# A change to a kernel

A Trainium2 kernel in raw Bass. Each change is traced through the code before it is run; then its result is given, and at the end why.

## The inputs

The reference program's inputs, by name, type and shape:

~~~text
x: float32 [8, 256, 256]
ctx_1024: float32 [8, 256, 256]
g_xattn: float32 [2]
g_ffn: float32 [2]
L0_ffn_gate_w: float32 [32, 256]
L0_ffn_gate_bias: float32 [32]
L0_ffn_w_gate: float32 [32, 128, 256]
L0_ffn_w_up: float32 [32, 128, 256]
L0_ffn_w_down: float32 [32, 256, 128]
L0_ffn_sh_gate: float32 [256, 256]
L0_ffn_sh_up: float32 [256, 256]
L0_ffn_sh_down: float32 [256, 256]
L1_xattn_Wq: float32 [256, 256]
L1_xattn_bq: float32 [256]
L1_xattn_Wk: float32 [256, 256]
L1_xattn_bk: float32 [256]
L1_xattn_Wv: float32 [256, 256]
L1_xattn_bv: float32 [256]
L1_xattn_Wo: float32 [256, 256]
L1_xattn_bo: float32 [256]
L1_ffn_gate_w: float32 [2, 256]
L1_ffn_w1: float32 [2, 256, 1024]
L1_ffn_b1: float32 [2, 1024]
L1_ffn_w2: float32 [2, 1024, 256]
L1_ffn_b2: float32 [2, 256]
L1_ffn_sw1: float32 [256, 1024]
L1_ffn_sb1: float32 [1024]
L1_ffn_sw2: float32 [1024, 256]
L1_ffn_sb2: float32 [256]
~~~

## The kernel

This version passes the check below. Parts that the changes do not touch are left out, as marked.

~~~python
from contextlib import ExitStack
import concourse.bass as bass
from concourse import mybir
F32 = mybir.dt.float32
F16 = mybir.dt.float16
BF16 = mybir.dt.bfloat16
ALU = mybir.AluOpType
ACT = mybir.ActivationFunctionType
AX = mybir.AxisListType
ds = bass.ds
P = 128
B, S, D = 8, 256, 256
TOK = B * S
NT = TOK // P
KC = D // P
CH = 512
NC = TOK // CH
CT = CH // P
E, INNER, GROUPS, TOP_GROUPS, TOP_K = 32, 128, 8, 4, 8
PER_GROUP = E // GROUPS
SHARED = 2
NE = E + SHARED
# ... lines 23 to 33 left out
WS = 64.0
EPS = 1e-5
# ... lines 36 to 39 left out
R_BV = R_BIAS + E
R_BO = R_BV + D
R_B2 = R_BO + D
ROWS = R_B2 + SOURCES * D
C_BQ, C_BK, C_B1 = 0, 4, 8
C_GW = C_B1 + BLOCKS
C_GD = C_GW + KC * E
COLS = C_GD + KC * 2
class Count:
    def __init__(self, engine, sem):
        self.engine, self.sem, self.at = engine, sem, 0
    def inc(self, ins):
        ins.then_inc(self.sem, 1)
        self.at = self.at + 1
        return ins
    def wait(self):
        self.engine.wait_ge(self.sem, self.at)
def since(engine, sem, count):
    if not isinstance(count, int) or count > 0:
        engine.wait_ge(sem, count)
def flat(t):
    return t[:, :, :].rearrange("p a n -> p (a n)")
def one(a):
    return a.rearrange("p a n -> p (a n)")
def two_layers(nc, x, ctx_in, ctxT_in, wexp, wrest, rows_in, cols_in, out):
    st = ExitStack()
    with st:
        def sb(name, shape, dt=F32):
            return st.enter_context(nc.sbuf_tensor(name, shape, dt))
        def sem(name):
            return st.enter_context(nc.semaphore(name))
        PAIRS = NE // 2
        UNITS = 2 * NC
        LAST = PAIRS - 1
        X = sb("X", [P, NT, D])
        TM = sb("TM", [P, NT, D])
        rows = sb("rows", [P, ROWS])
        cols = sb("cols", [P, COLS])
        tg = sb("tg", [P, 4])
        tgw = sb("tgw", [P, 4])
        ident = sb("ident", [P, D])
# ... lines 81 to 84 left out
        halfs = sb("halfs", [P, NT])
        stats = sb("stats", [P, NT, 6])
        mean = sb("mean", [P, NT])
        veps = sb("veps", [P, NT])
        rstd = sb("rstd", [P, NT])
        tA = sb("tA", [P, NT])
        tB = sb("tB", [P, NT])
        tC = sb("tC", [P, NT])
        rt = sb("rt", [P, NT])
        xm = sb("xm", [P, 2, D])
        hT_hi = sb("hT_hi", [P, KC, TOK], F16)
        hT_lo = sb("hT_lo", [P, KC, TOK], F16)
        uT_hi = sb("uT_hi", [P, KC, TOK], F16)
        uT_lo = sb("uT_lo", [P, KC, TOK], F16)
# ... lines 99 to 102 left out
        stage = sb("stage", [P, 4, D])
# ... lines 104 to 110 left out
        prod = sb("prod", [P, 2, CH])
        H_hi = sb("H_hi", [P, 4, CH], F16)
        H_lo = sb("H_lo", [P, 4, CH], F16)
# ... lines 114 to 117 left out
        slot4 = sb("slot4", [P, 4])
        waiter = sb("waiter", [P, 1])
        slotm = sb("slotm", [P, 1])
        bq4 = sb("bq4", [P, 4])
        bkc = sb("bkc", [P, 4])
        qa = sb("qa", [P, 2, 4 * S], F16)
        tgb = sb("tgb", [P, 2, D])
# ... lines 125 to 127 left out
        gd = sb("gd", [P, KC])
        gd_hi = sb("gd_hi", [P, KC, P], F16)
        gd_lo = sb("gd_lo", [P, KC, P], F16)
# ... lines 131 to 158 left out
        ps = st.enter_context(nc.psum_tensor("ps", [P, 8, 512], F32))
# ... lines 160 to 162 left out
        ident_ready, consts_ready, att_consts = sem("ident_ready"), sem("consts_ready"), sem("att_consts")
        pool_step, dve_step = sem("pool_step"), sem("dve_step")
        tanh_ready, decay_ready, squares_ready = sem("tanh_ready"), sem("decay_ready"), sem("squares_ready")
        scan_done, veps_ready, rstd_ready = sem("scan_done"), sem("veps_ready"), sem("rstd_ready")
        logits_done, gate_tanh_done, gw_split = sem("logits_done"), sem("gate_tanh_done"), sem("gw_split")
        router_done, weight_ready, x_out = sem("router_done"), sem("weight_ready"), sem("x_out")
        class Turn:
            def __init__(self, name):
                self.rows_ready = sem(name + "_rows_ready")
                self.turned = sem(name + "_turned")
                self.hi_done = sem(name + "_hi_done")
                self.lo_done = sem(name + "_lo_done")
        turns = [Turn(f"turn{n}") for n in range(3)]
# ... lines 176 to 178 left out
        pc_loaded, pc_hi_done, pc_split = sem("pc_loaded"), sem("pc_hi_done"), sem("pc_split")
        gate_up_done, silu_done, prod_done = sem("gate_up_done"), sem("silu_done"), sem("prod_done")
# ... lines 181 to 187 stand in the diff
        q_ready, k_ready, v_ready = sem("q_ready"), sem("k_ready"), sem("v_ready")
        rows_done, max_done = sem("rows_done"), sem("max_done")
        nm_turned, nm_ready = sem("nm_turned"), sem("nm_ready")
        sT_done, exp_done, masked = sem("sT_done"), sem("exp_done"), sem("masked")
        p_hi_done, p_split, av_done, av_read = sem("p_hi_done"), sem("p_split"), sem("av_done"), sem("av_read")
        cx_ready, cx_turned, c_hi_done, c_split = sem("cx_ready"), sem("cx_turned"), sem("c_hi_done"), sem("c_split")
        o_done, x_added = sem("o_done"), sem("x_added")
        gd_ready, diff_done, mask_ready, sources_ready = \
            sem("gd_ready"), sem("diff_done"), sem("mask_ready"), sem("sources_ready")
        h_done, relu_done, h_hi_done, h_split = sem("h_done"), sem("relu_done"), sem("h_hi_done"), sem("h_split")
# ... lines 198 to 203 stand in the diff
            return isinstance(i, int) and i == LAST
        def last_chunk(c):
            return isinstance(c, int) and c == NC - 1
# ... lines 207 to 212 left out
        def _(sp):
            sp.dma_start(rows[:, :], rows_in.broadcast_to([P, ROWS])).then_inc(rows_loaded, 16)
            for q in range(4):
                sp.dma_start(X[:, 4 * q:4 * q + 4, :], x[:, 4 * q:4 * q + 4, :]).then_inc(x_in[q], 16)
            for q in range(4):
                sp.dma_start(TM[:, 4 * q:4 * q + 4, :], ctx_in[:, 4 * q:4 * q + 4, :]).then_inc(ctx_loaded[q], 16)
            sp.dma_start(cols[:, :], cols_in).then_inc(cols_loaded, 16)
# ... lines 220 to 222 left out
            sp.wait_ge(scan_done, B)
            sp.dma_start(flat(TM), ctxT_in).then_inc(ctxT_loaded, 16)
# ... lines 225 to 243 left out
            for c in range(NC):
                sp.wait_ge(y_added, Y_AHEAD + c + 1)
                sp.dma_start(out[:, CT * c:CT * c + CT, :], X[:, CT * c:CT * c + CT, :]).then_inc(x_out, 16)
            sp.wait_ge(x_out, 16 * NC)
        @block.gpsimd
        def _(pool):
# ... lines 250 to 255 left out
            nc.gpsimd.memset(halfs[:, :], -0.5)
            step.inc(nc.gpsimd.memset(lower[:, :, :], 1.0))
            step.wait()
            nc.gpsimd.affine_select(out=lower[:, :, :], in_=lower[:, :, :], pattern=[[1, GROUPS], [-1, GROUPS]],
# ... lines 260 to 273 stand in the diff
            step.inc(nc.gpsimd.memset(headsel[:, :, :], 1.0))
            step.inc(nc.gpsimd.memset(slot4[:, :], 1.0))
# ... lines 276 to 289 left out
            step.inc(nc.gpsimd.affine_select(out=slot4[:, :], in_=slot4[:, :], pattern=[[-32, 4]], base=-16,
                                             channel_multiplier=1, compare_op=ALU.is_ge, fill=0.0))
# ... lines 292 to 309 stand in the diff
                nc.gpsimd.tensor_tensor(waiter[:, :], halfs[:, 0:1], halfs[:, 0:1], ALU.add)
                def cut(a, size, base, sign):
# ... lines 312 to 317 left out
                cut(SPAN + P, WINDOW, 0, 1).then_inc(masked, 1)
            def keys_lo(b, par):
                pool.wait_ge(kh_done, b + 1)
                nc.gpsimd.tensor_tensor(kl[par], tk, kh[par], ALU.subtract).then_inc(k_ready, 1)
            def values_lo(b, par):
# ... lines 323 to 345 stand in the diff
            nc.scalar.activation(tg[:, :], rows[:, R_G:R_G + 4], ACT.Tanh).then_inc(tanh_ready, 1)
            for q in range(4):
                act.wait_ge(ctx_loaded[q], 16)
                nc.scalar.activation(TM[:, 4 * q:4 * q + 4, :], TM[:, 4 * q:4 * q + 4, :], ACT.Square)\
                    .then_inc(squares_ready, 1)
            act.wait_ge(cols_loaded, 16)
            nc.scalar.activation(gw_hi[:, :], cols[:, C_GW:C_GW + KC * E], ACT.Copy, scale=WS).then_inc(gw_split, 1)
            def weights_hi(k, n):
                act.wait_ge(ew_loaded[k], 16 * n + 16)
# ... lines 355 to 367 stand in the diff
                for u in range(UNITS):
                    n = i * UNITS + u
                    act.wait_ge(gate_up_done, n + 1)
                    since(act, prod_done, n - 1)
                    nc.scalar.activation(act_s[:, u % 2, :], ps[:, u % 2, :], ACT.Silu, scale=1.0 / WS)\
                        .then_inc(silu_done, 1)
                    if u == 1:
                        weights_hi(1, i)
                    if u == 3 and last_pair(i):
                        act.wait_ge(ctxT_loaded, 16)
                        nc.scalar.activation(flat(uT_hi), flat(TM), ACT.Copy).then_inc(ctx_hi_done, 1)
                    if u == 3 and not last_pair(i):
                        act.wait_ge(pc_loaded, 16 * i + 16)
                        nc.scalar.activation(wr_hi[:, ds(i * PW, PW)], pc_raw[:, :], ACT.Copy, scale=WS)\
                            .then_inc(pc_hi_done, 1)
                    if u == 5 and not last_pair(i):
                        weights_hi(0, i + 1)
            silu_pair(0)
# ... lines 386 to 392 stand in the diff
                for g in range(4):
                    last = nc.scalar.activation(tq[:, g * D:g * D + D], ps[:, g // 2, (g % 2) * D:(g % 2) * D + D],
                                                ACT.Identity, bias=bq4[:, g:g + 1], scale=0.25 / WS)
                last.then_inc(tq_done, 1)
                act.wait_ge(tq_done, b + 1)
                nc.scalar.activation(qh, tq, ACT.Copy).then_inc(qh_done, 1)
# ... lines 399 to 406 left out
                nc.scalar.activation(kh[par], tk, ACT.Copy).then_inc(kh_done, 1)
# ... lines 408 to 411 left out
            def probabilities_hi(b, n):
                act.wait_ge(masked, MASKED_AHEAD + 8 * b + n + 1)
                since(act, av_done, 8 * b + n - 3)
                nc.scalar.activation(P_hi[:, n % 4, :, :], PT[:, n % 4, :, :], ACT.Copy).then_inc(p_hi_done, 1)
            def attend(b, par):
                for n in range(8):
                    act.wait_ge(sT_done, 8 * b + n + 1)
                    since(act, p_split, 8 * b + n - 3)
                    nc.scalar.activation(PT[:, n % 4, :, :], ps[:, 0:2, 0:2 * SPAN], ACT.Exp).then_inc(exp_done, 1)
                    if n >= 1:
                        probabilities_hi(b, n - 1)
                    if n == 2 and later(b):
                        context_hi(b - 1)
# ... lines 425 to 448 stand in the diff
            dve.sem_inc(h_split, SPLIT_AHEAD)
# ... lines 450 to 453 left out
            nc.vector.tensor_tensor_scan(decay[:, :], dec[:, :], ident[:, :], 0.0, ALU.mult, ALU.add)\
                .then_inc(decay_ready, 1)
            dve.wait_ge(tanh_ready, 1)
            step.inc(nc.vector.tensor_scalar(tgw[:, :], tg[:, :], 1.0 / WS, None, ALU.mult))
# ... lines 458 to 474 stand in the diff
                    last = tile_stats(t)
            step.inc(last)
            step.wait()
            moments()
            dve.wait_ge(rstd_ready, 1)
# ... lines 480 to 500 left out
            step.at = base + 3 * B
            step.wait()
            moments()
# ... lines 504 to 526 stand in the diff
                .then_inc(weight_ready, 1)
# ... lines 528 to 602 left out
            def weights_lo(k, n):
                dve.wait_ge(ew_hi_done[k], n + 1)
                nc.vector.scalar_tensor_tensor(ew_lo[:, k, :], ew_raw[:, k, :], WS, ew_hi[:, k, :], ALU.mult,
                                               ALU.subtract).then_inc(ew_split[k], 1)
            def gated(n, u):
                dve.wait_ge(silu_done, n + 1)
                since(dve, H_lo_done, n - 1)
                nc.vector.scalar_tensor_tensor(prod[:, u % 2, :], ps[:, 2 + u % 2, :], 1.0 / WS, act_s[:, u % 2, :],
                                               ALU.mult, ALU.mult).then_inc(prod_done, 1)
                dve.wait_ge(prod_done, n + 1)
                since(dve, down_done, n - 3)
                nc.vector.tensor_copy(H_hi[:, u % 4, :], prod[:, u % 2, :]).then_inc(H_hi_done, 1)
            def add_down(i, u):
                dve.wait_ge(down_done, i * UNITS + u + 1)
                e = 2 * i + u // NC
                for t in range(CT):
                    tile = (u % NC) * CT + t
                    of = weight[:, e, tile:tile + 1] if isinstance(i, int) else weight[:, ds(e, 1), tile]
                    last = nc.vector.scalar_tensor_tensor(
                        X[:, tile, :], ps[:, 4 + 2 * (u % 2) + t // 2, (t % 2) * D:(t % 2) * D + D], of,
                        X[:, tile, :], ALU.mult, ALU.add)
                last.then_inc(added, 1)
            def chunk_stats(u):
                dve.wait_ge(added, LAST * UNITS + u + 1)
# ... lines 627 to 632 stand in the diff
                        gated(i * UNITS + u + 2, u + 2)
                    add_down(i, u)
                    if u == 0:
# ... lines 636 to 645 stand in the diff
                                                       wr_hi[:, ds(i * PW, PW)], ALU.mult, ALU.subtract)\
# ... lines 647 to 654 stand in the diff
            dve.wait_ge(weight_ready, 1)
            pair(0)
# ... lines 657 to 692 stand in the diff
                nc.vector.scalar_tensor_tensor(qs, qh, slotm[:, 0:1], tq, ALU.mult, ALU.add).then_inc(q_ready, 1)
# ... lines 694 to 701 left out
            def maxima(b, n):
                qt, gp, jp = n // 4, (n // 2) % 2, n % 2
                dve.wait_ge(rows_done, 8 * b + n + 1)
                a = rows_bank(b, n)
                o = nm[:, qt, gp * 8 + jp * 4:gp * 8 + jp * 4 + 4].rearrange("p (j g) -> p j g", j=2)
                nc.vector.tensor_reduce(o, ps[:, a:a + 2, 0:2 * SPAN].rearrange("p a (g q) -> p a g q", g=2),
                                        AX.X, ALU.max, negate=True).then_inc(max_done, 1)
            def context_lo(b):
                dve.wait_ge(c_hi_done, b + 1)
                nc.vector.tensor_tensor(cT_lo, ps[:, 5, :].rearrange("p (k n) -> p k n", k=KC), cT_hi,
# ... lines 712 to 717 stand in the diff
            def batch_stats(b):
                dve.wait_ge(x_added, b + 1)
# ... lines 720 to 743 left out
            def attend(b, par):
                for n in range(8):
                    if n >= 2:
                        probabilities_lo(b, n - 2)
                    if n == 7:
                        half_context(b, 0)
                    if within(b + 1):
                        maxima(b + 1, n)
                    if n == 2 and later(b):
                        context_lo(b - 1)
                    if n == 4 and later(b):
                        add_attention(b - 1)
                probabilities_lo(b, 6)
                if within(b + 1):
                    turn_maxima(b + 1)
                probabilities_lo(b, 7)
                if within(b + 2):
                    split_queries(b + 2)
                if later(b):
                    batch_stats(b - 1)
                half_context(b, 1)
# ... lines 765 to 778 stand in the diff
                for par in (1, 0):
# ... lines 780 to 794 stand in the diff
                    dve.wait_ge(diff_done, c + 1)
                    nc.vector.tensor_scalar(second_mask, ps[:, 2, :], 0.0, None, ALU.is_gt).then_inc(mask_ready, 1)
                    dve.wait_ge(mask_ready, c + 1)
                if n in (1, 2):
                    mine, of = ((s1_hi, hT_hi), (s1_lo, hT_lo))[n - 1]
                    nc.vector.tensor_tensor(mine, of[:, :, cc], second_mask.unsqueeze(1).broadcast_to([P, KC, CH]),
                                            ALU.mult).then_inc(sources_ready, 1)
                if n in (3, 4):
# ... lines 803 to 810 stand in the diff
                    dve.wait_ge(d_done, D_AHEAD + n - 3)
                    nc.vector.tensor_copy(H_hi[:, u % 4, :], act_s[:, u % 2, :]).then_inc(h_hi_done, 1)
                    dve.wait_ge(h_hi_done, n + 1)
# ... lines 814 to 825 stand in the diff
            def three(o, a_hi, a_lo, b_hi, b_lo, start, stop, **kw):
# ... lines 827 to 830 left out
            for q in range(4):
                pe.wait_ge(squares_ready, q + 1)
                with pe.Fori(2 * q, 2 * q + 2) as b:
                    sq = [one(TM[:, ds(2 * b + h, 1), :]) for h in range(2)]
                    o = [one(ps[:, ds(b, 1), h * D:h * D + D]) for h in range(2)]
# ... lines 836 to 851 stand in the diff
                    pe.wait_ge(turns[0].lo_done, t // 2 + 1)
                c = slice(t * P, t * P + P)
# ... lines 854 to 858 left out
            def gate_up(i, u):
                buf = (u // NC) % 2
                c = slice((u % NC) * CH, (u % NC) * CH + CH)
                if u % NC == 0:
                    pe.wait_ge(ew_split[buf], i + 1 + u // UNITS)
# ... lines 864 to 870 left out
            def down(i, u):
                buf = u // NC
                n = i * UNITS + u
                pe.wait_ge(H_lo_done, n + 1)
# ... lines 875 to 881 left out
            def pair(i):
# ... lines 883 to 888 stand in the diff
            pe.wait_ge(gate_tanh_done, 1)
            pair(0)
# ... lines 891 to 900 stand in the diff
                        w = slice(at + k * QD + g * P, at + k * QD + g * P + P)
                        last = three(ps[:, bank + g // 2, (g % 2) * D:(g % 2) * D + D], wr_hi[:, w], wr_lo[:, w],
                                     hi[:, k, ds(b * S, S)], lo[:, k, ds(b * S, S)], k == 0, k == KC - 1)
# ... lines 904 to 920 left out
            def score_rows(b, par, n):
# ... lines 922 to 928 stand in the diff
                    j = 2 * jp + jj
                    bank = rows_bank(b, n) + jj
                    sl = slice(32 * j, 32 * j + 32)
                    nc.tensor.matmul(ps[:, bank, 0:2 * SPAN], identb[:, :], maskb[:, qt, :], start=True,
                                     stop=False, skip_group_check=True)
                    for gg in range(2):
                        last = nc.tensor.matmul(
                            ps[:, bank, gg * SPAN:gg * SPAN + SPAN],
                            by_group(qs)[sl, 2 * gp + gg, qt * P:qt * P + P],
                            by_group(kh[par])[sl, 2 * gp + gg, qt * WINDOW:qt * WINDOW + SPAN],
                            start=False, stop=(gg == 1), skip_group_check=True)
                last.then_inc(rows_done, 1)
            def score_columns(b, par, n):
# ... lines 942 to 944 left out
                else:
                    pe.wait_ge(exp_done, 8 * b + n)
                for jj in range(2):
                    j = 2 * jp + jj
                    bank = jj
# ... lines 950 to 978 left out
            def turn_context(b):
                pe.wait_ge(cx_ready, 2 * b + 2)
                for k in range(KC):
                    for qt in range(2):
                        last = nc.tensor.transpose(ps[:, 5, k * 2 * P + qt * P:k * 2 * P + qt * P + P],
                                                   cx[:, qt, k * P:k * P + P], ident[:, 0:P])
                last.then_inc(cx_turned, 1)
            def project_out(b):
                pe.wait_ge(c_split, b + 1)
                if within(b + 2):
                    pe.wait_ge(v_ready, b + 3)
                else:
                    pe.wait_ge(v_ready, B)
                    pe.wait_ge(x_added, b)
                for qt in range(2):
                    for k in range(KC):
                        w = slice(A_O + k * D, A_O + k * D + D)
                        c = slice(qt * P, qt * P + P)
                        last = three(ps[:, 4, qt * D:qt * D + D], cT_hi[:, k, c], cT_lo[:, k, c], wr_hi[:, w],
                                     wr_lo[:, w], k == 0, k == KC - 1)
                last.then_inc(o_done, 1)
# ... lines 1000 to 1005 left out
            def attend(b, par):
                pe.wait_ge(nm_ready, b + 1)
                pe.wait_ge(alone_loaded, 64 * b + 64)
                pe.wait_ge(k_ready, b + 1)
                for n in range(8):
                    score_columns(b, par, n)
                    if within(b + 1):
                        score_rows(b + 1, 1 - par, n)
                    if n == 1 and later(b):
                        turn_context(b - 1)
                    if n == 3 and later(b):
                        project_out(b - 1)
                    if n == 3:
                        pe.wait_ge(v_ready, b + 1)
                    if 3 <= n < 7:
                        values(b, par, n - 3)
                values(b, par, 4)
                if within(b + 2):
                    pe.wait_ge(exp_done, 8 * b + 8)
                    project_queries(b + 2)
                values(b, par, 5)
                if within(b + 1):
                    turn_maxima(b + 1)
                if within(b + 2):
                    project_keys(b + 2)
                values(b, par, 6)
# ... lines 1032 to 1058 stand in the diff
                for k in range(KC):
                    last = three(ps[:, 2, :], gd_hi[:, k, :], gd_lo[:, k, :], hT_hi[:, k, cc], hT_lo[:, k, cc],
# ... lines 1061 to 1085 left out
            def chunk(c):
                for u in range(BLOCKS):
                    if u + 2 < BLOCKS:
# ... lines 1089 to 1100 stand in the diff
def _layout(a):
    import numpy as np
# ... lines 1103 to 1109 left out
    for s in range(SHARED):
        cut = slice(s * P, s * P + P)
# ... lines 1112 to 1127 left out
    rows = c(np.concatenate([a["g_xattn"], a["g_ffn"], a["L0_ffn_gate_bias"], a["L1_xattn_bv"], a["L1_xattn_bo"],
                             a["L1_ffn_sb2"], a["L1_ffn_b2"][0], a["L1_ffn_b2"][1]]).reshape(1, -1))
    b1 = np.concatenate([a["L1_ffn_sb1"], a["L1_ffn_b1"].reshape(-1)]).reshape(BLOCKS, P).T
    cols = c(np.concatenate([a["L1_xattn_bq"][twice].reshape(4, P).T, a["L1_xattn_bk"][twice].reshape(4, P).T, b1,
# ... lines 1132 to 1144 left out
~~~

## The check

Each version is built for the chip and then run in the instruction-level simulator with its race detector on. The run must end, and the outputs must be finite and agree with the reference within bounds. A version can fail by a data race, a semaphore race, a deadlock, NaN or inf, wrong values, a read of memory that it has not written, or a refusal by the build. The simulator fills memory that was never written with NaN and refuses most reads of bytes that still belong to an earlier tile.

## Change 1, to the kernel above

~~~diff
--- before.py
+++ after.py
@@ -181,7 +181,7 @@
         H_hi_done, H_lo_done = sem("H_hi_done"), sem("H_lo_done")
         down_done, added = sem("down_done"), sem("added")
         ctx_hi_done, ctx_split = sem("ctx_hi_done"), sem("ctx_split")
-        bias_rows, bias_added = sem("bias_rows"), sem("bias_added")
+        bias_rows, bias_added, bias2_added = sem("bias_rows"), sem("bias_added"), sem("bias2_added")
         q_done, k_done, v_done = sem("q_done"), sem("k_done"), sem("v_done")
         tq_done, tk_done, qh_done, kh_done = sem("tq_done"), sem("tk_done"), sem("qh_done"), sem("kh_done")
         alone_zero, alone_loaded, v_hi_done = sem("alone_zero"), sem("alone_loaded"), sem("v_hi_done")
@@ -198,6 +198,11 @@
         d_done, y_added = sem("d_done"), sem("y_added")
         MASKED_AHEAD, SPLIT_AHEAD, D_AHEAD, Y_AHEAD = 1, 2, 4, 1
         LOOPED = (B - 4) // 2 * 2
+        TURN_ROWS, TURN, TURN_HI, TURN_LO = (6, 12), (8, 14), (9, 15), (10, 16)
+        EARLY = 8
+        FFN_EARLY = 12
+        def turn_bank(n):
+            return n if n < 2 else 5 + (n - 2) % 3
         def later(i):
             return not isinstance(i, int) or i > 0
         def last_pair(i):
@@ -260,14 +265,9 @@
                                     base=0, channel_multiplier=0, compare_op=ALU.is_gt, fill=0.0)
             pool.wait_ge(ident_ready, 1)
             nc.gpsimd.tensor_copy(identb[:, :], ident[:, 0:P]).then_inc(consts_ready, 1)
-            def inverse_root(n):
+            def inverse_root(n, a=0, z=NT):
                 pool.wait_ge(veps_ready, n)
-                nc.gpsimd.tensor_tensor(rstd[:, :], veps[:, :], halfs[:, :], ALU.pow).then_inc(rstd_ready, 1)
-            def add_bias(n, normalised):
-                pool.wait_ge(normalised.rows_ready, NT // 2)
-                with pool.Fori(0, NT) as t:
-                    xt = one(X[:, ds(t, 1), :])
-                    nc.gpsimd.tensor_tensor(xt, xt, tgb[:, n, :], ALU.add).then_inc(bias_added, 1)
+                nc.gpsimd.tensor_tensor(rstd[:, a:z], veps[:, a:z], halfs[:, a:z], ALU.pow).then_inc(rstd_ready, 1)
             inverse_root(1)
             inverse_root(2)
             step.inc(nc.gpsimd.memset(maskb[:, :, :], 0.0))
@@ -292,18 +292,25 @@
             step.wait()
             nc.gpsimd.affine_select(out=slot4[:, :], in_=slot4[:, :], pattern=[[32, 4]], base=31,
                                     channel_multiplier=-1, compare_op=ALU.is_ge, fill=0.0).then_inc(att_consts, 1)
-            with pool.Fori(0, PAIRS) as i:
+            def hidden_lo(i, u):
+                pool.wait_ge(H_hi_done, i * UNITS + u + 1)
+                nc.gpsimd.tensor_tensor(H_lo[:, u % 4, :], prod[:, u % 2, :], H_hi[:, u % 4, :], ALU.subtract)\
+                    .then_inc(H_lo_done, 1)
+            with pool.Fori(0, LAST) as i:
                 for u in range(UNITS):
-                    pool.wait_ge(H_hi_done, i * UNITS + u + 1)
-                    nc.gpsimd.tensor_tensor(H_lo[:, u % 4, :], prod[:, u % 2, :], H_hi[:, u % 4, :], ALU.subtract)\
-                        .then_inc(H_lo_done, 1)
-            inverse_root(3)
+                    hidden_lo(i, u)
+            pool.wait_ge(ctx_hi_done, 1)
+            for u in range(UNITS):
+                hidden_lo(LAST, u)
+                w = slice(u * TOK * KC // UNITS, (u + 1) * TOK * KC // UNITS)
+                nc.gpsimd.tensor_tensor(flat(uT_lo)[:, w], flat(TM)[:, w], flat(uT_hi)[:, w], ALU.subtract)\
+                    .then_inc(ctx_split, 1)
+            inverse_root(3, 0, EARLY)
             pool.wait_ge(pc_split, PIECES)
             for t in alone[:3]:
                 nc.gpsimd.memset(t, 0.0)
             nc.gpsimd.memset(alone[3], 0.0).then_inc(alone_zero, 1)
-            pool.wait_ge(bias_rows, 1)
-            add_bias(0, turns[1])
+            inverse_root(4, EARLY, NT)
             def mask(b, n):
                 pool.wait_ge(masked, MASKED_AHEAD + 8 * b + n)
                 pool.wait_ge(exp_done, 8 * b + n + 1)
@@ -323,23 +330,38 @@
                 pool.wait_ge(v_hi_done, b + 1)
                 nc.gpsimd.tensor_tensor(V2[par][:, :, HV:HV + DH], vt.rearrange("p (n d) -> p n d", d=DH),
                                         V2[par][:, :, 0:DH], ALU.subtract).then_inc(v_ready, 1)
+            def add_bias(b):
+                pool.wait_ge(turns[1].rows_ready, NT // 2)
+                xb = X[:, ds(2 * b, 2), :]
+                nc.gpsimd.tensor_tensor(xb, xb, tgb[:, 0, :].unsqueeze(1).broadcast_to([P, 2, D]), ALU.add)\
+                    .then_inc(bias_added, 1)
             def attend(b, par):
                 for n in range(8):
                     mask(b, n)
+                    if n == 3:
+                        add_bias(b)
                 if within(b + 2):
                     keys_lo(b + 2, par)
                     values_lo(b + 2, par)
-            for b in range(2):
-                keys_lo(b, b)
-                values_lo(b, b)
+            values_lo(0, 0)
+            pool.wait_ge(turns[1].turned, NT // 2)
+            keys_lo(0, 0)
+            keys_lo(1, 1)
+            values_lo(1, 1)
             attend(0, 0)
             with pool.Fori(0, LOOPED // 2) as i:
                 attend(2 * i + 1, 1)
                 attend(2 * i + 2, 0)
-            for b in range(LOOPED + 1, B):
+            for b in range(LOOPED + 1, B - 1):
                 attend(b, b % 2)
-            inverse_root(4)
-            add_bias(1, turns[2])
+            inverse_root(5, 0, FFN_EARLY)
+            attend(B - 1, (B - 1) % 2)
+            inverse_root(6, FFN_EARLY, NT)
+            with pool.Fori(0, NC) as c:
+                pool.wait_ge(turns[2].rows_ready, 2 * c + 2)
+                xc = X[:, ds(CT * c, CT), :]
+                nc.gpsimd.tensor_tensor(xc, xc, tgb[:, 1, :].unsqueeze(1).broadcast_to([P, CT, D]), ALU.add)\
+                    .then_inc(bias2_added, 1)
         @block.scalar
         def _(act):
             act.wait_ge(rows_loaded, 16)
@@ -355,13 +377,13 @@
                 since(act, down_done, UNITS * n - NC * (1 - k))
                 nc.scalar.activation(ew_hi[:, k, :], ew_raw[:, k, :], ACT.Copy, scale=WS).then_inc(ew_hi_done[k], 1)
             weights_hi(0, 0)
-            def turn_hi(t):
-                for n in range(NT // 2):
-                    act.wait_ge(t.turned, n + 1)
-                    nc.scalar.activation(hT_hi[:, :, n * 2 * P:(n + 1) * 2 * P],
-                                         ps[:, n % 4, :].rearrange("p (k n) -> p k n", k=KC), ACT.Copy)\
-                        .then_inc(t.hi_done, 1)
-            turn_hi(turns[0])
+            def turn_hi(t, n, bank):
+                act.wait_ge(t.turned, n + 1)
+                nc.scalar.activation(hT_hi[:, :, ds(n * 2 * P, 2 * P)],
+                                     ps[:, bank, :].rearrange("p (k n) -> p k n", k=KC), ACT.Copy)\
+                    .then_inc(t.hi_done, 1)
+            for n in range(NT // 2):
+                turn_hi(turns[0], n, n % 4)
             act.wait_ge(logits_done, 1)
             nc.scalar.activation(lg, ps[:, 4, :], ACT.Tanh, scale=0.5 / WS).then_inc(gate_tanh_done, 1)
             def silu_pair(i):
@@ -386,7 +408,6 @@
             with act.Fori(1, LAST) as i:
                 silu_pair(i)
             silu_pair(LAST)
-            turn_hi(turns[1])
             def query_key(b, par):
                 act.wait_ge(q_done, b + 1)
                 since(act, q_ready, b)
@@ -425,24 +446,35 @@
                 probabilities_hi(b, 7)
                 if within(b + 2):
                     query_key(b + 2, par)
+            for n in range(2):
+                turn_hi(turns[1], n, turn_bank(n))
             act.wait_ge(bias_rows, 1)
             query_key(0, 0)
+            for n in range(2, NT // 2):
+                turn_hi(turns[1], n, turn_bank(n))
             query_key(1, 1)
             attend(0, 0)
             with act.Fori(0, LOOPED // 2) as i:
                 attend(2 * i + 1, 1)
                 attend(2 * i + 2, 0)
-            for b in range(LOOPED + 1, B):
+            for b in range(LOOPED + 1, B - 1):
                 attend(b, b % 2)
+            turn_hi(turns[2], 0, 3)
+            turn_hi(turns[2], 1, 3)
+            attend(B - 1, (B - 1) % 2)
             context_hi(B - 1)
-            turn_hi(turns[2])
-            with act.Fori(0, NC) as c:
+            def relu_chunk(c):
                 for u in range(BLOCKS):
                     n = c * BLOCKS + u
                     act.wait_ge(h_done, n + 1)
                     act.wait_ge(h_split, SPLIT_AHEAD + n - 1)
                     nc.scalar.activation(act_s[:, u % 2, :], ps[:, u % 2, :], ACT.Relu,
                                          bias=cols[:, C_B1 + u:C_B1 + u + 1], scale=1.0 / WS).then_inc(relu_done, 1)
+                    if u in TURN_HI and not last_chunk(c):
+                        turn_hi(turns[2], 2 * c + 2 + TURN_HI.index(u), 3)
+            with act.Fori(0, NC - 1) as c:
+                relu_chunk(c)
+            relu_chunk(NC - 1)
         @block.vector
         def _(dve):
             step = Count(dve, dve_step)
@@ -458,17 +490,18 @@
             def tile_stats(t):
                 return nc.vector.bn_stats(stats[:, t, :] if isinstance(t, int) else one(stats[:, ds(t, 1), :]),
                                           X[:, t, :] if isinstance(t, int) else one(X[:, ds(t, 1), :]))
-            def moments():
-                step.inc(nc.vector.tensor_tensor(tA[:, :], stats[:, :, 1], stats[:, :, 4], ALU.add))
-                step.inc(nc.vector.tensor_tensor(tB[:, :], stats[:, :, 1], stats[:, :, 4], ALU.subtract))
-                step.inc(nc.vector.tensor_tensor(tC[:, :], stats[:, :, 2], stats[:, :, 5], ALU.add))
-                step.wait()
-                nc.vector.tensor_scalar(mean[:, :], tA[:, :], 0.5, None, ALU.mult)
-                step.inc(nc.vector.tensor_tensor(tB[:, :], tB[:, :], tB[:, :], ALU.mult))
-                step.wait()
-                step.inc(nc.vector.scalar_tensor_tensor(tC[:, :], tB[:, :], D / 4.0, tC[:, :], ALU.mult, ALU.add))
-                step.wait()
-                nc.vector.tensor_scalar(veps[:, :], tC[:, :], 1.0 / D, EPS, ALU.mult, ALU.add).then_inc(veps_ready, 1)
+            def moments(a=0, z=NT):
+                w = slice(a, z)
+                step.inc(nc.vector.tensor_tensor(tA[:, w], stats[:, w, 1], stats[:, w, 4], ALU.add))
+                step.inc(nc.vector.tensor_tensor(tB[:, w], stats[:, w, 1], stats[:, w, 4], ALU.subtract))
+                step.inc(nc.vector.tensor_tensor(tC[:, w], stats[:, w, 2], stats[:, w, 5], ALU.add))
+                step.wait()
+                nc.vector.tensor_scalar(mean[:, w], tA[:, w], 0.5, None, ALU.mult)
+                step.inc(nc.vector.tensor_tensor(tB[:, w], tB[:, w], tB[:, w], ALU.mult))
+                step.wait()
+                step.inc(nc.vector.scalar_tensor_tensor(tC[:, w], tB[:, w], D / 4.0, tC[:, w], ALU.mult, ALU.add))
+                step.wait()
+                nc.vector.tensor_scalar(veps[:, w], tC[:, w], 1.0 / D, EPS, ALU.mult, ALU.add).then_inc(veps_ready, 1)
             for q in range(4):
                 dve.wait_ge(x_in[q], 16)
                 for t in range(4 * q, 4 * q + 4):
@@ -504,23 +537,27 @@
             dve.wait_ge(gw_split, 1)
             nc.vector.scalar_tensor_tensor(gw_lo[:, :], cols[:, C_GW:C_GW + KC * E], WS, gw_hi[:, :], ALU.mult,
                                            ALU.subtract).then_inc(gw_split, 1)
-            def turn_rows(t, n):
-                since(dve, t.turned, n - 1)
+            def turn_rows(t, n, at=None):
+                if at is None:
+                    since(dve, t.turned, n - 1)
+                    at = n % 2
                 for h in range(2):
-                    c = 2 * n + h
-                    last = nc.vector.tensor_scalar(stage[:, 2 * (n % 2) + h, :], X[:, c, :], mean[:, c:c + 1],
-                                                   rstd[:, c:c + 1], ALU.subtract, ALU.mult)
+                    c = ds(2 * n + h, 1)
+                    last = nc.vector.tensor_scalar(stage[:, 2 * at + h, :], one(X[:, c, :]), mean[:, c],
+                                                   rstd[:, c], ALU.subtract, ALU.mult)
                 last.then_inc(t.rows_ready, 1)
+            def turn_lo(t, n, bank):
+                dve.wait_ge(t.hi_done, n + 1)
+                cut = ds(n * 2 * P, 2 * P)
+                nc.vector.tensor_tensor(hT_lo[:, :, cut], ps[:, bank, :].rearrange("p (k n) -> p k n", k=KC),
+                                        hT_hi[:, :, cut], ALU.subtract).then_inc(t.lo_done, 1)
             def turn(t):
                 turn_rows(t, 0)
                 turn_rows(t, 1)
                 for n in range(NT // 2):
                     if n + 2 < NT // 2:
                         turn_rows(t, n + 2)
-                    dve.wait_ge(t.hi_done, n + 1)
-                    cut = slice(n * 2 * P, (n + 1) * 2 * P)
-                    nc.vector.tensor_tensor(hT_lo[:, :, cut], ps[:, n % 4, :].rearrange("p (k n) -> p k n", k=KC),
-                                            hT_hi[:, :, cut], ALU.subtract).then_inc(t.lo_done, 1)
+                    turn_lo(t, n, n % 4)
             dve.wait_ge(rstd_ready, 2)
             turn(turns[0])
             nc.vector.tensor_copy(weight[:, 0:SHARED, :], tgw[:, 2:3].unsqueeze(2).broadcast_to([P, SHARED, NT]))\
@@ -627,6 +664,27 @@
                 for t in range(CT):
                     last = tile_stats((u % NC) * CT + t)
                 return last
+            def more_constants():
+                step.inc(nc.vector.tensor_tensor(gd[:, :], cols[:, C_GD + 1:C_GD + 4:2], cols[:, C_GD:C_GD + 3:2],
+                                                 ALU.subtract))
+                step.wait()
+                step.inc(nc.vector.tensor_scalar(gd[:, :], gd[:, :], WS, None, ALU.mult))
+                step.wait()
+                wide = gd[:, :].unsqueeze(2).broadcast_to([P, KC, P])
+                step.inc(nc.vector.tensor_copy(gd_hi[:, :, :], wide))
+                step.wait()
+                nc.vector.tensor_tensor(gd_lo[:, :, :], wide, gd_hi[:, :, :], ALU.subtract).then_inc(gd_ready, 1)
+                nc.vector.tensor_scalar(bq4[:, :], cols[:, C_BQ:C_BQ + 4], 0.25, None, ALU.mult)
+                nc.vector.tensor_copy(bkc[:, :], cols[:, C_BK:C_BK + 4])
+                nc.vector.tensor_scalar(tgb[:, 0, :], rows[:, R_BO:R_BO + D], tg[:, 1:2], None, ALU.mult)
+                step.inc(nc.vector.tensor_tensor(tgb[:, 1, :], rows[:, R_B2:R_B2 + D], rows[:, R_B2 + D:R_B2 + 2 * D],
+                                                 ALU.add))
+                step.wait()
+                step.inc(nc.vector.tensor_tensor(tgb[:, 1, :], tgb[:, 1, :], rows[:, R_B2 + 2 * D:R_B2 + 3 * D], ALU.add))
+                step.wait()
+                nc.vector.tensor_scalar(tgb[:, 1, :], tgb[:, 1, :], tg[:, 3:4], None, ALU.mult).then_inc(bias_rows, 1)
+                dve.wait_ge(att_consts, 1)
+                nc.vector.tensor_reduce(slotm[:, :], slot4[:, :], AX.X, ALU.add, negate=True)
             def pair(i):
                 for u in range(UNITS):
                     if not last_pair(i) or u < UNITS - 2:
@@ -636,10 +694,6 @@
                         weights_lo(1, i)
                     if not later(i) and 1 <= u < 7:
                         router_parts[u - 1]()
-                    if u == 2 and last_pair(i):
-                        dve.wait_ge(ctx_hi_done, 1)
-                        nc.vector.tensor_tensor(flat(uT_lo), flat(TM), flat(uT_hi), ALU.subtract)\
-                            .then_inc(ctx_split, 1)
                     if u == 2 and not last_pair(i):
                         dve.wait_ge(pc_hi_done, i + 1)
                         nc.vector.scalar_tensor_tensor(wr_lo[:, ds(i * PW, PW)], pc_raw[:, :], WS,
@@ -647,8 +701,18 @@
                             .then_inc(pc_split, 1)
                     if u == 4 and not last_pair(i):
                         weights_lo(0, i + 1)
-                    if last_pair(i) and u > NC:
-                        chunk_stats(u - 1)
+                    if last_pair(i) and NC < u < UNITS - 1:
+                        last = chunk_stats(u - 1)
+                    if last_pair(i) and u == UNITS - 2:
+                        step.inc(last)
+                        step.wait()
+                        moments(0, EARLY)
+                        more_constants()
+                        dve.wait_ge(rstd_ready, 3)
+                        turn_rows(turns[1], 0)
+                        turn_rows(turns[1], 1)
+                        for n in range(2):
+                            turn_lo(turns[1], n, turn_bank(n))
             weights_lo(0, 0)
             gated(0, 0)
             gated(1, 1)
@@ -657,36 +721,15 @@
             with dve.Fori(1, LAST) as i:
                 pair(i)
             pair(LAST)
+            chunk_stats(UNITS - 2)
             step.inc(chunk_stats(UNITS - 1))
             step.wait()
-            moments()
-            step.inc(nc.vector.tensor_tensor(gd[:, :], cols[:, C_GD + 1:C_GD + 4:2], cols[:, C_GD:C_GD + 3:2],
-                                             ALU.subtract))
-            step.wait()
-            step.inc(nc.vector.tensor_scalar(gd[:, :], gd[:, :], WS, None, ALU.mult))
-            step.wait()
-            wide = gd[:, :].unsqueeze(2).broadcast_to([P, KC, P])
-            step.inc(nc.vector.tensor_copy(gd_hi[:, :, :], wide))
-            step.wait()
-            nc.vector.tensor_tensor(gd_lo[:, :, :], wide, gd_hi[:, :, :], ALU.subtract).then_inc(gd_ready, 1)
-            nc.vector.tensor_scalar(bq4[:, :], cols[:, C_BQ:C_BQ + 4], 0.25, None, ALU.mult)
-            nc.vector.tensor_copy(bkc[:, :], cols[:, C_BK:C_BK + 4])
-            nc.vector.tensor_scalar(tgb[:, 0, :], rows[:, R_BO:R_BO + D], tg[:, 1:2], None, ALU.mult)
-            step.inc(nc.vector.tensor_tensor(tgb[:, 1, :], rows[:, R_B2:R_B2 + D], rows[:, R_B2 + D:R_B2 + 2 * D],
-                                             ALU.add))
-            step.wait()
-            step.inc(nc.vector.tensor_tensor(tgb[:, 1, :], tgb[:, 1, :], rows[:, R_B2 + 2 * D:R_B2 + 3 * D], ALU.add))
-            step.wait()
-            nc.vector.tensor_scalar(tgb[:, 1, :], tgb[:, 1, :], tg[:, 3:4], None, ALU.mult).then_inc(bias_rows, 1)
-            dve.wait_ge(att_consts, 1)
-            nc.vector.tensor_reduce(slotm[:, :], slot4[:, :], AX.X, ALU.add, negate=True)
+            moments(EARLY, NT)
             for par in range(2):
                 nc.vector.memset(V2[par][:, :, DH], 1.0)
                 last = nc.vector.memset(V2[par][:, :, DH + HV], 0.0)
             step.inc(last)
             step.wait()
-            dve.wait_ge(rstd_ready, 3)
-            turn(turns[1])
             def split_queries(b):
                 dve.wait_ge(qh_done, b + 1)
                 since(dve, alone_loaded, 64 * b)
@@ -712,6 +755,7 @@
                                         ALU.subtract).then_inc(c_split, 1)
             def add_attention(b):
                 dve.wait_ge(o_done, b + 1)
+                dve.wait_ge(bias_added, b + 1)
                 xb = flat(X[:, ds(2 * b, 2), :])
                 nc.vector.scalar_tensor_tensor(xb, ps[:, 4, :], tgw[:, 1:2], xb, ALU.mult, ALU.add)\
                     .then_inc(x_added, 1)
@@ -765,14 +809,28 @@
                 if within(b + 2):
                     split_values(b + 2, par)
             STEPS = 3
+            def turn_two(n):
+                turn_lo(turns[1], n, turn_bank(n))
+                turn_lo(turns[1], n + 1, turn_bank(n + 1))
+            dve.wait_ge(rstd_ready, 4)
+            turn_rows(turns[1], 2)
+            turn_rows(turns[1], 3)
             split_queries(0)
             split_values(0, 0)
-            for n in range(8):
+            turn_two(2)
+            turn_rows(turns[1], 4)
+            turn_rows(turns[1], 5)
+            for n in range(4):
                 maxima(0, n)
+            turn_two(4)
+            turn_rows(turns[1], 6)
+            turn_rows(turns[1], 7)
+            for n in range(4, 8):
+                maxima(0, n)
+            turn_two(6)
             turn_maxima(0)
             split_queries(1)
             split_values(1, 1)
-            dve.wait_ge(bias_added, NT)
             attend(0, 0)
             base = step.at
             with dve.Fori(0, LOOPED // 2) as i:
@@ -780,15 +838,21 @@
                     step.at = base + 2 * STEPS * i + STEPS * (1 - par)
                     attend(2 * i + 2 - par, par)
             step.at = base + STEPS * LOOPED
-            for b in range(LOOPED + 1, B):
+            for b in range(LOOPED + 1, B - 1):
                 attend(b, b % 2)
+            moments(0, FFN_EARLY)
+            dve.wait_ge(rstd_ready, 5)
+            for n in range(2):
+                since(dve, turns[2].turned, n)
+                turn_rows(turns[2], n, 0)
+            for n in range(2):
+                turn_lo(turns[2], n, 3)
+            attend(B - 1, (B - 1) % 2)
             context_lo(B - 1)
             add_attention(B - 1)
             step.inc(batch_stats(B - 1))
             step.wait()
-            moments()
-            dve.wait_ge(rstd_ready, 4)
-            turn(turns[2])
+            moments(FFN_EARLY, NT)
             def source(c, n):
                 cc = ds(c * CH, CH)
                 if n == 0:
@@ -803,8 +867,7 @@
                     mine, of, other = ((s0_hi, hT_hi, s1_hi), (s0_lo, hT_lo, s1_lo))[n - 3]
                     dve.wait_ge(sources_ready, 4 * c + n - 2)
                     nc.vector.tensor_tensor(mine, of[:, :, cc], other, ALU.subtract).then_inc(sources_ready, 1)
-            dve.wait_ge(bias_added, 2 * NT)
-            with dve.Fori(0, NC) as c:
+            def switched_chunk(c):
                 for u in range(BLOCKS):
                     n = c * BLOCKS + u
                     dve.wait_ge(relu_done, n + 1)
@@ -814,12 +877,21 @@
                     nc.vector.tensor_tensor(H_lo[:, u % 4, :], act_s[:, u % 2, :], H_hi[:, u % 4, :], ALU.subtract)\
                         .then_inc(h_split, 1)
                     source(c, u)
+                    if u in TURN_ROWS and not last_chunk(c):
+                        dve.wait_ge(rstd_ready, 6)
+                        turn_rows(turns[2], 2 * c + 2 + TURN_ROWS.index(u), 0)
+                    if u in TURN_LO and not last_chunk(c):
+                        turn_lo(turns[2], 2 * c + 2 + TURN_LO.index(u), 3)
                 dve.wait_ge(d_done, D_AHEAD + BLOCKS * c + BLOCKS)
+                dve.wait_ge(bias2_added, c + 1)
                 for t in range(CT):
                     xt = one(X[:, ds(CT * c + t, 1), :])
                     last = nc.vector.scalar_tensor_tensor(xt, ps[:, 4 + t // 2, (t % 2) * D:(t % 2) * D + D],
                                                           tgw[:, 3:4], xt, ALU.mult, ALU.add)
                 last.then_inc(y_added, 1)
+            with dve.Fori(0, NC - 1) as c:
+                switched_chunk(c)
+            switched_chunk(NC - 1)
         @block.tensor
         def _(pe):
             pe.sem_inc(d_done, D_AHEAD)
@@ -836,16 +908,16 @@
                     nc.tensor.matmul(o[0], decay[:, 0:P], sq[0], start=True, stop=True)
                     nc.tensor.matmul(o[1], decay[:, P:D], sq[0], start=True, stop=False)
                     nc.tensor.matmul(o[1], decay[:, 0:P], sq[1], start=False, stop=True).then_inc(scan_done, 1)
-            def turn(t):
-                for n in range(NT // 2):
-                    pe.wait_ge(t.rows_ready, n + 1)
-                    since(pe, t.lo_done, n - 3)
-                    for k in range(KC):
-                        for h in range(2):
-                            last = nc.tensor.transpose(ps[:, n % 4, k * 2 * P + h * P:k * 2 * P + h * P + P],
-                                                       stage[:, 2 * (n % 2) + h, k * P:k * P + P], ident[:, 0:P])
-                    last.then_inc(t.turned, 1)
-            turn(turns[0])
+            def turn(t, n, at, bank):
+                pe.wait_ge(t.rows_ready, n + 1)
+                for k in range(KC):
+                    for h in range(2):
+                        last = nc.tensor.transpose(ps[:, bank, k * 2 * P + h * P:k * 2 * P + h * P + P],
+                                                   stage[:, 2 * at + h, k * P:k * P + P], ident[:, 0:P])
+                last.then_inc(t.turned, 1)
+            for n in range(NT // 2):
+                since(pe, turns[0].lo_done, n - 3)
+                turn(turns[0], n, n % 2, n % 4)
             pe.wait_ge(gw_split, 2)
             for t in range(NT):
                 if t % 2 == 0:
@@ -883,6 +955,9 @@
                 for u in range(UNITS):
                     if not last_pair(i) or u < UNITS - 2:
                         gate_up(i, u + 2)
+                    if last_pair(i) and u == UNITS - 1:
+                        for n in range(2):
+                            turn(turns[1], n, n, turn_bank(n))
                     down(i, u)
             gate_up(0, 0)
             gate_up(0, 1)
@@ -891,10 +966,9 @@
             with pe.Fori(1, LAST) as i:
                 pair(i)
             pair(LAST)
-            turn(turns[1])
-            pe.wait_ge(turns[1].lo_done, NT // 2)
+            pe.wait_ge(turns[1].lo_done, 1)
             pe.wait_ge(consts_ready, 1)
-            pe.wait_ge(ctx_split, 1)
+            pe.wait_ge(ctx_split, UNITS)
             def project_wide(b, at, bank, hi, lo, done):
                 for g in range(4):
                     for k in range(KC):
@@ -922,7 +996,7 @@
                 qt, gp, jp = n // 4, (n // 2) % 2, n % 2
                 if n == 0:
                     pe.wait_ge(q_ready, b + 1)
-                    pe.wait_ge(k_ready, b + 1)
+                    pe.wait_ge(kh_done, b + 1)
                 elif later(b) or n >= 2:
                     pe.wait_ge(max_done, 8 * b + n if later(b) else n - 1)
                 for jj in range(2):
@@ -1032,27 +1106,38 @@
                 if within(b + 2):
                     project_values(b + 2)
                 values(b, par, 7)
+            def turn_two(m):
+                for n in (m, m + 1):
+                    since(pe, turns[1].lo_done, n - 2 if n >= 5 else 0)
+                    turn(turns[1], n, n % 2, turn_bank(n))
+            pe.wait_ge(turns[1].lo_done, 2)
             project_queries(0)
             project_keys(0)
+            pe.wait_ge(added, PAIRS * UNITS)
             project_values(0)
-            for n in range(8):
+            turn_two(2)
+            for n in range(4):
                 score_rows(0, 0, n)
+            turn_two(4)
+            for n in range(4, 8):
+                score_rows(0, 0, n)
+            turn_two(6)
             pe.wait_ge(max_done, 8)
             project_queries(1)
             turn_maxima(0)
             project_keys(1)
             project_values(1)
+            pe.wait_ge(turns[1].lo_done, NT // 2)
             attend(0, 0)
             with pe.Fori(0, LOOPED // 2) as i:
                 attend(2 * i + 1, 1)
                 attend(2 * i + 2, 0)
-            for b in range(LOOPED + 1, B):
+            for b in range(LOOPED + 1, B - 1):
                 attend(b, b % 2)
-            turn_context(B - 1)
-            project_out(B - 1)
-            turn(turns[2])
-            pe.wait_ge(gd_ready, 1)
-            pe.wait_ge(turns[2].lo_done, NT // 2)
+            for n in range(2):
+                since(pe, turns[2].lo_done, n)
+                turn(turns[2], n, 0, 3)
+            attend(B - 1, (B - 1) % 2)
             sources = ((hT_hi, hT_lo), (s0_hi, s0_lo), (s1_hi, s1_lo))
             def difference(c):
                 cc = ds(c * CH, CH)
@@ -1089,12 +1174,23 @@
                         hidden(c, u + 2)
                     elif not last_chunk(c):
                         if u + 2 == BLOCKS:
+                            pe.wait_ge(turns[2].lo_done, 2 * c + 4)
                             difference(c + 1)
                         hidden(c + 1, u + 2 - BLOCKS)
+                    if u in TURN and not last_chunk(c):
+                        n = 2 * c + 2 + TURN.index(u)
+                        pe.wait_ge(turns[2].lo_done, n)
+                        turn(turns[2], n, 0, 3)
                     second(c, u)
+            pe.wait_ge(gd_ready, 1)
+            pe.wait_ge(turns[2].lo_done, 2)
+            pe.wait_ge(exp_done, 8 * B)
             difference(0)
             hidden(0, 0)
             hidden(0, 1)
+            turn_context(B - 1)
+            project_out(B - 1)
+            pe.wait_ge(x_added, B)
             with pe.Fori(0, NC - 1) as c:
                 chunk(c)
             chunk(NC - 1)
~~~

### Trace

1. Hunks in order.
- Semaphore bias2_added is added.
- New constants appear: TURN_ROWS/TURN/TURN_HI/TURN_LO, EARLY 8, FFN_EARLY 12. turn_bank(n) gives 0, 1, then 5, 6, 7, 5, 6, 7.
- Pool: inverse_root takes a slice. The H_lo loop shrinks to LAST trips. Then come a wait on ctx_hi_done, the last pair's hidden_lo calls, and uT_lo in eight slices with ctx_split incs. add_bias moves into attend, and the FFN bias goes per chunk.
- ACT: turn_hi is per n and bank, and the turns[1] and turns[2] copies are spread out; relu_chunk is peeled.
- DVE: moments is sliced, turn_rows/turn_lo are split, and more_constants moves into pair(LAST) at u=6. The uT_lo subtraction is removed from pair, add_attention waits on bias_added, and switched_chunk waits on bias2_added.
- PE: turn is per n, and turns[1] n=0,1 go into pair(LAST) at u=7. The ctx_split wait becomes UNITS. score_rows waits on kh_done. The turns[2] transposes enter chunk, and the B-1 output projection moves after hidden(0,1).

2. Sizes: NT=16, NC=4, CT=4, PAIRS=17, LAST=16, UNITS=8. LOOPED=4, so attend runs 0, then 1..4, then 5 and 6, then 7. Every batch is covered once.

3. Removed from DVE is `dve.wait_ge(ctx_hi_done, 1)` with the subtraction. On Pool the replacement is `pool.wait_ge(ctx_hi_done, 1)`, then `for u in range(UNITS): hidden_lo(LAST, u)` followed by a uT_lo slice. The width is 2048*2/8 = 512 columns, and eight slices cover 4096. PE's `pe.wait_ge(ctx_split, UNITS)` matches eight incs. The operands are TM, uT_hi and uT_lo, all SBUF, which GpSimd may access.

4. Question: where does the Pool's wait stand relative to work that ctx_hi_done itself needs? The increment is in ACT's silu_pair: `if u == 3 and last_pair(i): act.wait_ge(ctxT_loaded, 16)`, then the Copy with `.then_inc(ctx_hi_done, 1)`. In the same trip, before it, stands `act.wait_ge(gate_up_done, n + 1)`, with n = 16*8+3 = 131. So ACT needs gate_up_done >= 132.

5. PE's gate_up count: the prologue issues units 0 and 1, and each pair(i) issues gate_up(i, u+2) before down(i, u). The tail of pair(15) issues units 128 (u=6) and 129 (u=7). pair(16), u=0, issues gate_up(16, 2), unit 130, the 131st. Next on PE is down(16, 0), with `n = i * UNITS + u` = 128 and `pe.wait_ge(H_lo_done, n + 1)` = 129. Unit 131, the 132nd, is issued only at u=1, behind that wait.

6. H_lo_done supply: the only increment in the printed lines is in hidden_lo. `with pool.Fori(0, LAST) as i` runs 16 trips of 8, giving 128. The 129th is hidden_lo(LAST, 0), which sits behind `pool.wait_ge(ctx_hi_done, 1)`. The sem_inc head starts printed or named concern masked, h_split, d_done and y_added, through their AHEAD constants. None is named for H_lo_done.

7. Could another increment of ctx_hi_done free the Pool? The printed code has only the ACT one. Could ACT reach it earlier? Its stream is in order: silu 128, 129 (and weights_hi(1, 16)), 130, then 131 with its wait of 132. The Copy follows. Lines 875-881 of down are left out, but they come after the H_lo_done wait, so they cannot issue unit 131 first.

8. The cycle, with values: Pool waits for ctx_hi_done 1 (at 0). ACT waits for gate_up_done 132 (at 131). PE waits for H_lo_done 129 (at 128). In the old code the Pool ran all 17 trips of H_lo with no such wait, and DVE took ctx_hi_done at u=2. DVE's add_down(16, 2) is past gate-up unit 132 on PE, so there was no cycle. DVE in the new code stops too: add_down(16, 0) waits for down_done 129, which follows down(16, 0).

9. Does anything fail before this point? Pool's inverse_root(1) and (2) use the full range as before. turns[0] keeps bank n % 4 and stage n % 2. PE waits `since(pe, turns[0].lo_done, n - 3)`, and turn_rows with at=None waits turned n-1. DVE reads mean[:, c] with c = ds(...), a [P,1] scalar as before. The first pairs are otherwise unchanged.

10. The ds slice for stage rows: `one(X[:, c, :])` is three-dimensional and flattens to [P, D], which is legal. Static n in turn_hi's ds is fine.

11. Later places, briefly. In pair(LAST) at u=6, DVE waits rstd_ready 3 after gated(…,7) was issued at u=5, so Pool's hidden_lo(LAST, 7) would not depend on it. PE's turn at u=7 stands before down(16, 7), while DVE's u=6 needs only down(16, 6), so that part has no cycle. hT_hi columns 0:256 are rewritten only after turned, which is behind gate_up unit 135 in PE order; matmuls complete in program order, as the Trainium skill's TensorE page states.

12. add_bias(b) at n=3 of Pool's attend(b) precedes add_attention(b) in attend(b+1), closed by `dve.wait_ge(bias_added, b + 1)`. bias2_added c+1 is fed by a chunk loop that waits rows_ready 2c+2. Both lie beyond the stall.

13. Weighing: the three-way wait among Pool, ACT and PE at the start of the last pair is fixed by the in-order streams and does not depend on timing. Nothing found fails earlier. The expected outcome is that the run stops in pair(16), with Pool on ctx_hi_done, ACT on gate_up_done 132 and PE on H_lo_done 129.

Verdict before the run: it deadlocks (chance of passing: 3 in 100).

### Result

The version deadlocked.

~~~text
DeadlockException: Deadlock detected!
simulate(): machine quiescent with 6 timeline(s) still parked — deadlock:
  Core 0: PL waits for ACT, ACT waits for PE, PE waits for PL.
  The program has branches, so an instruction said to be still to come may never run.
  Core 0: PL is stuck at I-244 (EventSemaphore, just before kernel.py:297): ctx_hi_done (Sem156) is 0 and must be >= 1. ACT I-902 (Activation, kernel.py:400) would add 1, but comes 2 instructions after I-899, where ACT is stuck.
  Core 0: ACT is stuck at I-899 (EventSemaphore, just before kernel.py:394): gate_up_done (Sem149) is 131 and must be >= 132. PE I-4367 (Matmult, kernel.py:901) would add 1, but comes 24 instructions after I-4342, where PE is stuck; 4 more instructions would add to it.
  Core 0: PE is stuck at I-4342 (EventSemaphore, just before kernel.py:899): H_lo_done (Sem153) is 128 and must be >= 129. PL I-245 (TensorTensor, kernel.py:297) would add 1, but comes 1 instruction after I-244, where PL is stuck; 7 more instructions would add to it.
  Core 0: SP is stuck at I-105 (EventSemaphore, just before kernel.py:245): alone_zero (Sem168) is 0 and must be >= 1. PL I-274 (Memset, kernel.py:312) would add 1, but comes 21 instructions after I-244, where PL is stuck.
  Core 0: DVE is stuck at I-2312 (TensorScalarPtr, kernel.py:647): H_lo_done (Sem153) is 128 and must be >= 129. PL I-245 (TensorTensor, kernel.py:297) would add 1, but comes 1 instruction after I-244, where PL is stuck; 7 more instructions would add to it.
~~~

## Trying a fix

Steps 4 to 8 found this cycle. PL's I-244 waits for ctx_hi_done 1, ACT for gate_up_done 132, PE for H_lo_done 129. A repair must issue `hidden_lo(LAST, 0)` before Pool's wait and keep that wait before the first `uT_lo` slice.

~~~diff
--- before.py
+++ after.py
@@ -300,7 +300,8 @@
                 for u in range(UNITS):
                     hidden_lo(i, u)
-            pool.wait_ge(ctx_hi_done, 1)
             for u in range(UNITS):
                 hidden_lo(LAST, u)
+                if u == 0:
+                    pool.wait_ge(ctx_hi_done, 1)
                 w = slice(u * TOK * KC // UNITS, (u + 1) * TOK * KC // UNITS)
                 nc.gpsimd.tensor_tensor(flat(uT_lo)[:, w], flat(TM)[:, w], flat(uT_hi)[:, w], ALU.subtract)\
~~~

The first call raises H_lo_done to 129, so PE passes `down(LAST, 0)` and issues the unit that makes gate_up_done 132; ACT then reaches its Copy and frees Pool. All eight slices still follow the wait, and no count changes. The main risk is a fault hidden so far: the earlier `alone` memsets, moved turns and reused buffers rest partly on left-out aliases. The printed later waits show no cycle. Chance of passing: 70 in 100.

The patched version passed the check.

The run confirms that one `hidden_lo` ahead of the wait ends the deadlock; the patched version was not run on a chip. The patch cures the fault and adds no wait. It keeps the uT_lo work on Pool in eight slices, and `hidden_lo(LAST, 1)` still stands behind ACT's Copy at u = 3; that Copy does not need H_lo_done 130, so no ring closes there. The try's "A repair must issue `hidden_lo(LAST, 0)` before Pool's wait" is too strict: it holds only while the uT_lo work stays on Pool and ACT's Copy stays at u = 3. Giving the subtraction back to DVE, or making the Copy at an earlier unit whose gate-up does not need H_lo_done 129, would also break this ring. The single run tests no other hunk of the change alone.

## Why change 1 failed

The rule that decides the case: each engine takes its stream in order, so a wait may not stand before an instruction that the awaited increment itself needs. It comes from the code and the message. Before the change DVE made the ctx_hi_done wait, and the Pool's H_lo loop had none, so the ring could not close.

A chip would hang as well (not run); the Trainium skill's page "Debugging Trainium Hangs" lists unsatisfiable waits as a cause.

The trace in hindsight. The forecast of a deadlock was right, and steps 4 to 6 decided it.

Step 8 has one false part: "add_down(16, 0) waits for down_done 129" as the place where DVE stops. DVE stops earlier, in the `gated` call for unit 130 at u = 0, where `since(dve, H_lo_done, n - 1)` asks 129; the message shows DVE waiting on H_lo_done. The ring itself is unaffected.

Step 6 argued from the names of the AHEAD constants that H_lo_done has no head start, with some lines left out; the printed value 128 settles that. The places in steps 11 and 12 lie beyond the stall and were not reached in the first run; the patched version passes with them.

To carry over. When work moves to another engine with its wait, list what the awaited increment itself needs, and check that the new engine owes none of it behind that wait, especially in a peeled last trip.
